# A change to a kernel

A Trainium2 kernel in Tile for eight cores. Each change is traced through the code before it is run; then its result is given, and at the end why.

## The inputs

From the reference program:

~~~python
kernel_name = 'mk_adaln_d1_jaxref_r8_c2e7fd'
_drawn_inputs = setup_float32
def setup_float32(seed: int=0):
    np.random.seed(seed)
    _w = jnp.asarray
    def _L0_attn_setup():
        import jax, jax.numpy as jnp
        import numpy as np
        B, L, C = (2, 512, 128)
        H, WIN = (16, 128)
        D = C // H
        key = jax.random.key(0)
        ks = jax.random.split(key, 9)
        s = 0.02
        return {'x': jax.random.normal(ks[0], (B, L, C), jnp.float32), 'wq': jax.random.normal(ks[1], (C, C), jnp.float32) * s, 'bq': jnp.zeros((C,), jnp.float32), 'wk': jax.random.normal(ks[2], (C, C), jnp.float32) * s, 'bk': jnp.zeros((C,), jnp.float32), 'wv': jax.random.normal(ks[3], (C, C), jnp.float32) * s, 'bv': jnp.zeros((C,), jnp.float32), 'wo': jax.random.normal(ks[4], (C, C), jnp.float32) * s, 'bo': jnp.zeros((C,), jnp.float32)}
    _L0_attn_in = _L0_attn_setup()
    def _L0_ffn_setup():
        import jax, jax.numpy as jnp
        import numpy as np
        W_SCALE = 0.02
        TOP_K = 2
        key = jax.random.key(0)
        ks = jax.random.split(key, 5)
        B, S, H, I, E = (2, 128, 128, 512, 8)
        return {'x': jax.random.normal(ks[0], (B, S, H), dtype=jnp.float32), 'gate': jax.random.normal(ks[1], (H, E), dtype=jnp.float32) * W_SCALE, 'experts_w1': jax.random.normal(ks[2], (E, H, I), dtype=jnp.float32) * W_SCALE, 'experts_w2': jax.random.normal(ks[3], (E, I, H), dtype=jnp.float32) * W_SCALE, 'experts_w3': jax.random.normal(ks[4], (E, H, I), dtype=jnp.float32) * W_SCALE}
    _L0_ffn_in = _L0_ffn_setup()
    _L0_c = _w((lambda *s: np.random.randn(*s).astype(np.float32) * 0.05)(8, 128))
    _L0_wmod = _w((lambda *s: np.random.randn(*s).astype(np.float32) * 0.05)(128, 6 * 128) * 128 ** (-0.5))
    _d = {'L0_attn_x': _L0_attn_in['x'], 'L0_attn_wq': _L0_attn_in['wq'], 'L0_attn_bq': _L0_attn_in['bq'], 'L0_attn_wk': _L0_attn_in['wk'], 'L0_attn_bk': _L0_attn_in['bk'], 'L0_attn_wv': _L0_attn_in['wv'], 'L0_attn_bv': _L0_attn_in['bv'], 'L0_attn_wo': _L0_attn_in['wo'], 'L0_attn_bo': _L0_attn_in['bo'], 'L0_ffn_gate': _L0_ffn_in['gate'], 'L0_ffn_experts_w1': _L0_ffn_in['experts_w1'], 'L0_ffn_experts_w2': _L0_ffn_in['experts_w2'], 'L0_ffn_experts_w3': _L0_ffn_in['experts_w3'], 'L0_c': _L0_c, 'L0_wmod': _L0_wmod}
    _x0 = _d['L0_attn_x']
    _d['L0_attn_x'] = jax.random.normal(jax.random.fold_in(jax.random.key(0), 1), (8, 256, 128), dtype=_x0.dtype)
    del _x0
    return _d
def setup_float32(seed=0):
    import zlib
    import numpy as np
    out = dict(_drawn_inputs(seed))
    spreads = {'L0_attn_bq': (0.0, 0.8),
     'L0_attn_bk': (0.0, 0.8),
     'L0_attn_bv': (0.0, 0.8),
     'L0_attn_bo': (0.0, 0.323)}
    factors = {'L0_attn_wq': 8.0,
     'L0_attn_wk': 8.0,
     'L0_attn_wv': 8.0,
     'L0_attn_wo': 8.0,
     'L0_ffn_gate': 8.0,
     'L0_ffn_experts_w1': 8.0,
     'L0_ffn_experts_w2': 8.0,
     'L0_ffn_experts_w3': 8.0}
    for name, (base, spread) in spreads.items():
        noise = np.random.default_rng([zlib.crc32(name.encode()), seed]).standard_normal(out[name].shape)
        drawn = base * np.exp(spread * noise) if base else spread * noise
        out[name] = jnp.asarray(drawn.astype(out[name].dtype))
    for name, factor in factors.items():
        out[name] = (out[name] * factor).astype(out[name].dtype)
    return out
def setup_inputs():
    return {k: jnp.asarray(v).astype(jnp.bfloat16) for k, v in setup_float32(0).items()}
~~~

## The kernel

This version passes the check below.

~~~python
from contextlib import ExitStack
import ml_dtypes
import numpy as np
import concourse.bass as bass
import concourse.tile as tile
from concourse import mybir
from concourse.libnrt import PhysicalAddress, get_dma_mask_from_physical, logical_to_physical_core_id
dt = mybir.dt
BF, F16, F32 = dt.bfloat16, dt.float16, dt.float32
AF = mybir.ActivationFunctionType
OP = mybir.AluOpType
SAFE = 1e-30
ALL = ("core_a", "core_b", "hbm")
def input_shard_spec():
    return {"L0_attn_x": (ALL, None, None), "L0_c": (ALL, None)}
C_ID, C_MJ, C_ON, C_MM, C_LO, C_N = 0, 128, 132, 260, 516, 772
def _consts():
    t = np.zeros((128, C_N), np.float32)
    i = np.arange(128)
    t[:, C_ID:C_ID + 128] = np.eye(128)
    for j in range(4):
        t[:, C_ON + 32 * j + 8 * j:C_ON + 32 * j + 8 * j + 8] = 1.0
        t[:, C_MJ + j] = (i % 32) // 8 == j
    t[:, C_MM:C_MM + 128] = i[:, None] <= i[None, :]
    t[:, C_MM + 128:C_MM + 256] = i[:, None] >= i[None, :]
    t[:, C_LO:C_LO + 128] = i[:, None] >= i[None, :]
    t[:, C_LO + 128:C_LO + 256] = i[:, None] <= i[None, :]
    t[64:, C_MM:C_MM + 64] = t[64:, C_MM + 192:C_MM + 256]
    t[:, C_MM:C_MM + 256] = (t[:, C_MM:C_MM + 256] - 1.0) * 1e38
    return t.astype(ml_dtypes.bfloat16)
def _counts():
    q = np.arange(256)
    r = np.concatenate([np.zeros(256), np.where(q < 128, 128 - q, q - 127)])
    return r[None].astype(ml_dtypes.bfloat16)
def kernel(tc: tile.TileContext, ins: dict, outs: list) -> None:
    nc = tc.nc
    V, S, G, T = nc.vector, nc.scalar, nc.gpsimd, nc.tensor
    out = outs[0]
    I = {k[3:]: v[:] for k, v in ins.items()}
    cdram = nc.inline_tensor(_consts(), name="ktable")
    sdram = nc.inline_tensor(np.repeat(np.eye(128, 4), 128, axis=1).astype(ml_dtypes.bfloat16), name="kselect")
    ndram = nc.inline_tensor(_counts(), name="kcounts")
    with ExitStack() as st:
        sb = st.enter_context(tc.tile_pool(name="sb", bufs=1))
        pp = st.enter_context(tc.tile_pool(name="pp", bufs=1, space=bass.MemoryType.PSUM))
        def t_(name, shape, d=F32):
            return sb.tile(shape, d, name=name)
        def bank(name, shape):
            return pp.tile(shape, F32, name=name, tag="bank", bufs=7)
        every = [t_("every%d" % t, [128, 8, 128], BF) for t in range(2)]
        okall = t_("okall", [128, 8, 1], BF)
        far = [nc.dram_tensor("far%d" % t, [8, 16, 1024], BF) for t in range(2)]
        cc = st.enter_context(tc.collective(replica_groups=[list(range(8))], shared_outs=[e[:] for e in every] + [okall[:]] + [f[:, :, :] for f in far], sems=5))
        st.enter_context(tc.manual_schedule())
        col = lambda a: a.rearrange("(k o) -> k o", o=1)
        row = lambda a: a.rearrange("(o k) -> o k", o=1)
        xi = t_("xi", [128, 2, 128], BF)
        nc.sync.dma_start(xi[:], I["attn_x"].rearrange("b (p t) c -> p (b t) c", t=2))
        ccol = t_("ccol", [128, 1], BF)
        nc.sync.dma_start(ccol[:], I["c"].rearrange("o k -> k o"))
        wmod = t_("wmod", [128, 768], BF)
        nc.sync.dma_start(wmod[:], I["wmod"])
        kt = t_("kt", [128, C_N], BF)
        nc.sync.dma_start(kt[:], cdram[:, :])
        wqkv = t_("wqkv", [128, 4, 128], BF)
        for i, n in enumerate(("wk", "wq", "wv")):
            nc.sync.dma_start(wqkv[:, i], I["attn_" + n])
        bcol = t_("bcol", [128, 2], BF)
        for i, n in enumerate(("bk", "bq")):
            nc.sync.dma_start(bcol[:, i:i + 1], col(I["attn_" + n]))
        bvrow = t_("bvrow", [1, 128], BF)
        nc.sync.dma_start(bvrow[:], row(I["attn_bv"]))
        cnt = t_("cnt", [1, 512], BF)
        nc.sync.dma_start(cnt[:], ndram[:, :])
        bocol = t_("bocol", [128, 1], BF)
        nc.sync.dma_start(bocol[:], col(I["attn_bo"]))
        nc.sync.dma_start(wqkv[:, 3], I["attn_wo"])
        xs = t_("xs", [128, 2, 128], BF)
        nc.sync.dma_start(xs[:], I["attn_x"].rearrange("b (t p) c -> p (b t) c", t=2))
        gate = t_("gate", [128, 8], BF)
        nc.sync.dma_start(gate[:], I["ffn_gate"])
        w1 = t_("w1", [128, 8, 512], BF)
        w3 = t_("w3", [128, 8, 512], BF)
        w2 = t_("w2", [128, 8, 4, 128], BF)
        for e in range(0, 8, 4):
            r, r2 = slice(e, e + 4), slice(4 - e, 8 - e)
            nc.sync.dma_start(w2[:, r2], I["ffn_experts_w2"][r2].rearrange("e (p q) h -> p e q h", q=4))
            nc.sync.dma_start(w1[:, r], I["ffn_experts_w1"][r].rearrange("e h i -> h e i"))
            nc.sync.dma_start(w3[:, r], I["ffn_experts_w3"][r].rearrange("e h i -> h e i"))
        sel = t_("sel", [128, 512], BF)
        nc.sync.dma_start(sel[:], sdram[:, :])
        warm = t_("warm", [128, 512], BF)
        V.memset(warm[:], 0.0)
        mhalf = t_("mhalf", [128, 2])
        V.memset(mhalf[:], -0.5)
        onesr = t_("onesr", [1, 256], BF)
        V.memset(onesr[:], 1.0)
        onesb = t_("onesb", [128, 128], BF)
        G.memset(onesb[:], 1.0)
        vm = t_("vm", [128, 2, 4 * 136], BF)
        G.memset(vm[:], 0.0)
        rwb = t_("rwb", [128, 128], BF)
        G.memset(rwb[:], 0.0)
        io = t_("io", [128, 8])
        G.iota(io[:], pattern=[[1, 8]], base=0, channel_multiplier=0, allow_small_or_imprecise_dtypes=True)
        pnd = pp.tile([128, 2, 256], F32, name="pnd", tag="nd", bufs=1)
        def dummy(n, w=256):
            for _ in range(n):
                T.matmul(pnd[:].rearrange("p a q -> p (a q)")[:, 0:w], lhsT=warm[:, 0:128], rhs=warm[:, 0:w], start=True, stop=True)
        dummy(13)
        def warm_up(n, dst, w=128):
            for _ in range(n):
                T.matmul(dst, lhsT=warm[:, 0:128], rhs=warm[:, 0:w], start=True, stop=True, skip_group_check=True)
        def rsqrt(mv, n):
            rs = t_("rs", [128, n])
            V.tensor_scalar(out=rs[:], in0=mv[:, 0:n, 1], scalar1=1e-5, scalar2=None, op0=OP.add)
            G.tensor_tensor(out=rs[:], in0=rs[:], in1=mhalf[:, 0:n], op=OP.pow)
            return rs
        def normed(src, mv, k, rs):
            hn = t_("hn", [128, 128], F16)
            V.tensor_scalar(out=hn[:], in0=src, scalar1=mv[:, k, 0:1], scalar2=rs[:, k:k + 1], op0=OP.subtract, op1=OP.mult)
            return hn
        sb_tile = sb.tile
        uid = [0]
        def t_(name, shape, d=F32):
            uid[0] += 1
            return sb_tile(shape, d, name="%s_%d" % (name, uid[0]))
        mv1 = t_("mv1", [128, 2, 2])
        s61 = t_("s61", [128, 2, 6])
        for t in range(2):
            V.bn_stats(s61[:, t], xi[:, t])
        c2 = t_("c2", [128, 1])
        V.tensor_scalar(out=c2[:], in0=ccol[:], scalar1=0.5, scalar2=None, op0=OP.mult)
        for t in range(2):
            V.bn_aggr(mv1[:, t], s61[:, t])
        rs1 = rsqrt(mv1, 2)
        th = t_("th", [128, 1])
        S.activation(th[:], ccol[:], AF.Tanh, scale=0.5)
        scf = t_("scf", [128, 1], F16)
        V.scalar_tensor_tensor(out=scf[:], in0=th[:], scalar=1.0, in1=c2[:], op0=OP.add, op1=OP.mult)
        pm = bank("pm", [128, 6])
        for i in range(6):
            T.matmul(pm[:, i:i + 1], lhsT=wmod[:, 128 * i:128 * i + 128], rhs=scf[:], start=True, stop=True)
        dummy(3)
        mod = t_("mod", [128, 6])
        V.tensor_copy(out=mod[:], in_=pm[:])
        hn1 = [normed(xi[:, t], mv1, t, rs1) for t in range(2)]
        V.tensor_scalar(out=mod[:, 1::3], in0=mod[:, 1::3], scalar1=1.0, scalar2=None, op0=OP.add)
        idf = t_("idf", [128, 128])
        S.copy(idf[:], kt[:, C_ID:C_ID + 128])
        mj = t_("mj", [128, 4])
        S.mul(mj[:], kt[:, C_MJ:C_MJ + 4], float(1.0 / np.sqrt(8.0)))
        bqk = t_("bqk", [128, 2])
        G.tensor_copy(out=bqk[:], in_=bcol[:])
        hT = t_("hT", [128, 256], F16)
        kT = t_("kT", [128, 256], F16)
        qm = t_("qm", [128, 4, 256], F16)
        pts = [bank("pt", [128, 128]) for t in range(2)]
        for t in range(2):
            T.matmul(pts[t][:], lhsT=hn1[t][:], rhs=kt[:, C_ID:C_ID + 128], start=True, stop=True)
        hTv = hT[:].rearrange("c (p t) -> c t p", t=2)
        V.tensor_scalar(out=hTv[:, 0], in0=pts[0][:], scalar1=mod[:, 1:2], scalar2=mod[:, 0:1], op0=OP.mult, op1=OP.add)
        S.activation(hTv[:, 1], pts[1][:], AF.Identity, scale=mod[:, 1:2], bias=mod[:, 0:1])
        ex = t_("ex", [128, 4, 4, 2, 4, 64], BF)
        rden = t_("rden", [128, 256])
        aT = t_("aT", [128, 256], F16)
        QR = [slice(64 * w, 64 * w + 64) for w in range(4)]
        def bias(w):
            tl = [bank("ps", [128, 2, 4, 64]) for g in range(4)]
            for g in range(4):
                T.matmul(tl[g][:, 1], lhsT=kt[:, C_ID:C_ID + 128],
                         rhs=kt[:, C_MM + 64 * w:C_MM + 64 * w + 64].rearrange("p (o q) -> p o q", o=1).to_broadcast([128, 4, 64]),
                         start=True, stop=False, skip_group_check=True)
            return tl
        def score(w, tl=None):
            qb = w // 2
            if w == 3:
                tl = [bank("ps", [128, 4, 64]) for _ in range(4)]
                for g in range(4):
                    pr = slice(32 * g, 32 * g + 32)
                    T.matmul(tl[g][:], lhsT=kT[pr, 128:256], rhs=qm[pr, :, QR[3]], start=True, stop=True, skip_group_check=True)
                return tl
            tl = tl or bias(w)
            for g in range(4):
                pr = slice(32 * g, 32 * g + 32)
                T.matmul(tl[g][:, 0], lhsT=kT[pr, 128 * qb:128 * qb + 128], rhs=qm[pr, :, QR[w]], start=False, stop=True,
                         skip_group_check=True)
            for g in range(4):
                pr = slice(32 * g, 32 * g + 32)
                if w == 0:
                    T.matmul(tl[g][0:64, 1], lhsT=kT[pr, 128:192], rhs=qm[pr, :, QR[0]], start=False, stop=True, skip_group_check=True,
                             tile_position=(32 * g, 0))
                    T.matmul(tl[g][64:128, 1], lhsT=kT[pr, 64:128], rhs=qm[pr, :, QR[3]], start=False, stop=True, skip_group_check=True,
                             tile_position=(32 * g, 64))
                else:
                    kb = 1 - qb
                    T.matmul(tl[g][:, 1], lhsT=kT[pr, 128 * kb:128 * kb + 128], rhs=qm[pr, :, QR[w]], start=False, stop=True,
                             skip_group_check=True)
            return tl
        def exps(w, tl):
            if w == 3:
                for g in range(4):
                    S.activation(ex[:, 3, g, 0], tl[g][:], AF.Exp)
                return
            for g in range(4):
                S.activation(ex[:, w, g], tl[g][:], AF.Exp)
        def av(qs, sl, kp, kb, qw, stop):
            n = len(qs)
            r = slice(64 * qs[0], 64 * qs[0] + 64 * n)
            for j in range(4):
                for k in range(2):
                    for g in range(4):
                        lh = vm[kp, kb, 128 * j + 32 * g:128 * j + 32 * g + 32] if k == 0 else kt[kp, C_ON + 32 * j:C_ON + 32 * j + 32]
                        T.matmul(pnd[32 * g:32 * g + 32, k, r], lhsT=lh, rhs=ex[kp, qw:qw + n, g, sl, j], start=False,
                                 stop=stop and j == 3, skip_group_check=True, tile_position=(kp.start, 32 * g))
        KA, KL, KH = slice(0, 128), slice(0, 64), slice(64, 128)
        tl1 = bias(1)
        def proj_in(i):
            p = bank("pi", [128, 256])
            T.matmul(p[:], lhsT=wqkv[:, i], rhs=hT[:], start=True, stop=True)
            return p
        def qmask(t, lo, hi):
            n = hi - lo
            V.scalar_tensor_tensor(out=qm[:, :, 128 * t + lo:128 * t + hi],
                                   in0=pq[:, 128 * t + lo:128 * t + hi].rearrange("c (o q) -> c o q", o=1).to_broadcast([128, 4, n]),
                                   scalar=bqk[:, 1:2], in1=mj[:].rearrange("c (j o) -> c j o", o=1).to_broadcast([128, 4, n]),
                                   op0=OP.add, op1=OP.mult)
        gc = t_("gc", [128, 3])
        sg2 = t_("sg2", [128, 2])
        ga2 = mod[:, 2::3]
        V.tensor_scalar(out=sg2[:], in0=ga2, scalar1=0.0, scalar2=2.0, op0=OP.is_ge, op1=OP.mult)
        V.tensor_scalar(out=sg2[:], in0=sg2[:], scalar1=1.0, scalar2=None, op0=OP.subtract)
        V.tensor_tensor(out=gc[:, 0:2], in0=ga2, in1=sg2[:], op=OP.mult)
        V.scalar_tensor_tensor(out=gc[:, 0:2], in0=gc[:, 0:2], scalar=0.25, in1=sg2[:], op0=OP.max, op1=OP.mult)
        pk = proj_in(0)
        S.activation(kT[:], pk[:], AF.Identity, bias=bqk[:, 0:1])
        pq = proj_in(1)
        qmask(0, 64, 128)
        qmask(0, 0, 64)
        qmask(1, 64, 128)
        dg = t_("dg", [128, 3, 128], F16)
        G.tensor_tensor(out=gc[:, 2:3], in0=gc[:, 0:1], in1=bocol[:], op=OP.mult)
        def diag():
            V.tensor_tensor(out=dg[:], in0=kt[:, C_ID:C_ID + 128].rearrange("p (o c) -> p o c", o=1).to_broadcast([128, 3, 128]),
                            in1=gc[:].rearrange("p (b o) -> p b o", o=1).to_broadcast([128, 3, 128]), op=OP.mult)
        def norm_a(lo, hi):
            r = slice(lo, hi)
            V.reciprocal(rden[:, r], pnd[:, 1, r])
            V.tensor_tensor(out=aT[:, r], in0=pnd[:, 0, r], in1=rden[:, r], op=OP.mult)
        def value():
            pv = pnd[:, 0].rearrange("p (b c) -> p b c", b=2)
            for kb in range(2):
                T.matmul(pv[:, kb], lhsT=hT[:, 128 * kb:128 * kb + 128], rhs=wqkv[:, 2], start=True, stop=False)
                T.matmul(pv[:, kb], lhsT=onesr[:, 0:128], rhs=bvrow[:], start=False, stop=True)
            for kb in range(2):
                V.tensor_copy(
                    out=vm[:, kb].rearrange("p (j x) -> p j x", x=136)[:, :, 0:128].rearrange("p j (g y) -> p j g y", y=32)[:, :, :, 0:8],
                    in_=pv[:, kb].rearrange("p (g j d) -> p j g d", g=4, j=4))
        exps(1, score(1, tl1))
        diag()
        value()
        qmask(1, 0, 64)
        exps(0, score(0))
        pg = bank("pg", [128, 256])
        T.matmul(pg[:], lhsT=onesb[:], rhs=dg[:, 0:2].rearrange("p a c -> p (a c)"), start=True, stop=True)
        gg = t_("gg", [128, 2, 128])
        V.tensor_copy(out=gg[:].rearrange("p a c -> p (a c)"), in_=pg[:])
        gbb = t_("gbb", [128, 128], BF)
        G.tensor_copy(out=gbb[:], in_=gg[:, 1])
        wog = t_("wog", [128, 128], F16)
        G.tensor_tensor(out=wog[:], in0=wqkv[:, 3], in1=gg[:, 0], op=OP.mult)
        gatef = t_("gatef", [128, 8])
        G.tensor_copy(out=gatef[:], in_=gate[:])
        T.matmul(pnd[:].rearrange("p a q -> p (a q)"), lhsT=onesr[:, 0:128], rhs=cnt[:], start=True, stop=False, skip_group_check=True)
        av([1], 1, KA, 1, 1, False)
        av([1], 0, KA, 0, 1, True)
        norm_a(64, 128)
        exps(2, score(2))
        w2g = t_("w2g", [128, 4, 4, 128], BF)
        def scale_w2(e, h):
            r = slice(2 * h, 2 * h + 2)
            G.tensor_tensor(out=w2g[:, e - 4, r], in0=w2[:, e, r],
                            in1=gbb[:].rearrange("p (o c) -> p o c", o=1).to_broadcast([128, 2, 128]), op=OP.mult)
        for h in range(4):
            scale_w2(4 + h // 2, h % 2)
        h2b = [t_("h2b", [128, 128], BF) for t in range(2)]
        h2f = [t_("h2f", [128, 128]) for t in range(2)]
        x2 = [t_("x2", [128, 128]) for t in range(2)]
        rwt = [t_("rwt", [128, 8]) for t in range(2)]
        def proj(t):
            py = bank("py", [128, 512])
            if t == 0:
                warm_up(1, py[:], 512)
            T.matmul(py[:, 0:128], lhsT=kt[:, C_ID:C_ID + 128], rhs=xs[:, t], start=True, stop=False)
            T.matmul(py[:, 0:128], lhsT=onesb[:], rhs=dg[:, 2], start=False, stop=False)
            T.matmul(py[:, 0:128], lhsT=aT[:, 128 * t:128 * t + 128], rhs=wog[:], start=False, stop=True)
            return py[:, 0:128]
        def resid_steps(t, py, into):
            s6 = t_("s6", [128, 6])
            V.bn_stats(s6[:], py)
            if t == 1:
                S.activation(x2[t][:], py, AF.Copy)
            yield
            mv = t_("mv", [128, 1, 2])
            V.bn_aggr(mv[:, 0], s6[:])
            yield
            into.extend([py if t == 0 else x2[t][:], mv, rsqrt(mv, 1)])
        def resid(t, py):
            into = []
            for _ in resid_steps(t, py, into):
                pass
            return into
        def norm2(t, src, mv, rs):
            hn = t_("hn", [128, 128])
            V.tensor_scalar(out=hn[:], in0=src, scalar1=mv[:, 0, 0:1], scalar2=rs[:, 0:1], op0=OP.subtract, op1=OP.mult)
            if t == 0:
                S.activation(x2[t][:], src, AF.Copy)
            return hn
        def h2_steps(t, hn):
            pt = bank("pt", [128, 512])
            if t == 0:
                warm_up(1, pt[:], 512)
            T.transpose(pt[:, 0:128], hn[:], idf[:])
            yield
            if t == 0:
                V.tensor_scalar(out=h2b[t][:], in0=pt[:, 0:128], scalar1=mod[:, 4:5], scalar2=mod[:, 3:4], op0=OP.mult, op1=OP.add)
                S.activation(h2f[t][:], pt[:, 0:128], AF.Identity, scale=mod[:, 4:5], bias=mod[:, 3:4])
            else:
                V.tensor_scalar(out=h2f[t][:], in0=pt[:, 0:128], scalar1=mod[:, 4:5], scalar2=mod[:, 3:4], op0=OP.mult, op1=OP.add)
            yield
            if t == 1:
                V.tensor_copy(out=h2b[t][:], in_=h2f[t][:])
        def h2(t, hn):
            for _ in h2_steps(t, hn):
                pass
        def route_steps(t, into):
            pl = bank("pl", [128, 8])
            mx, mi = t_("mx", [128, 8]), t_("mi", [128, 8], dt.uint32)
            dm, mif = t_("dm", [128, 1]), t_("mif", [128, 2])
            pick, sm, df = t_("pick", [128, 2, 8]), t_("sm", [128, 8]), t_("df", [128, 8])
            T.matmul(pl[:], lhsT=h2f[t][:], rhs=gatef[:], start=True, stop=True)
            yield
            V.max(mx[:], pl[:])
            yield
            V.max_index(mi[:], mx[:], pl[:])
            G.tensor_copy(out=mif[:], in_=mi[:, 0:2])
            for i in range(2):
                G.tensor_scalar(out=pick[:, i], in0=io[:], scalar1=mif[:, i:i + 1], scalar2=0.5, op0=OP.is_equal, op1=OP.mult)
            G.tensor_tensor(out=sm[:], in0=pick[:, 0], in1=pick[:, 1], op=OP.add)
            G.tensor_tensor(out=df[:], in0=pick[:, 1], in1=pick[:, 0], op=OP.subtract)
            yield
            V.tensor_tensor(out=dm[:], in0=mx[:, 1:2], in1=mx[:, 0:1], op=OP.subtract)
            into.extend([dm, sm, df])
        def route(t):
            into = []
            for _ in route_steps(t, into):
                pass
            return into
        def squash(dm, sm, df):
            S.activation(dm[:], dm[:], AF.Tanh, scale=0.5)
        def weigh(t, dm, sm, df):
            V.scalar_tensor_tensor(out=rwt[t][:], in0=df[:], scalar=dm[:], in1=sm[:], op0=OP.mult, op1=OP.add)
        res = [t_("res", [128, 128], BF) for t in range(2)]
        hid = {}
        h2r = t_("h2r", [128, 4, 128], BF)
        def rows_b(dm, sm, df):
            V.scalar_tensor_tensor(out=rwb[:, 0:4], in0=df[:, 4:8], scalar=dm[:], in1=sm[:, 4:8], op0=OP.mult, op1=OP.add)
        def rows_t():
            rwr = t_("rwr", [128, 128], BF)
            p = bank("prt", [128, 128])
            T.matmul(p[:], lhsT=rwb[:], rhs=kt[:, C_ID:C_ID + 128], start=True, stop=True)
            S.copy(rwr[:], p[:])
            return rwr
        def rows_pe(rwr):
            p = bank("prw", [128, 4, 128])
            for e in range(4):
                T.matmul(p[:, e], lhsT=sel[:, 128 * e:128 * e + 128], rhs=rwr[:], start=True, stop=True)
            return p
        def rows(p):
            V.tensor_tensor(out=h2r[:], in0=p[:], in1=h2f[1][:].rearrange("p (o c) -> p o c", o=1).to_broadcast([128, 4, 128]), op=OP.mult)
        def up_pe(t, e):
            ps = [bank("pu", [128, 4, 128]) for _ in range(2)]
            for p, w in zip(ps, (w1, w3)):
                for q in range(4):
                    T.matmul(p[:, q], lhsT=w[:, e].rearrange("h (p q) -> h q p", q=4)[:, q],
                             rhs=h2r[:, e - 4] if w is w3 and t == 1 and e >= 4 else h2b[t][:], start=True, stop=True)
            return ps
        sgs = {}
        def halves(t, e):
            return [slice(0, 2), slice(2, 4)] if t == 1 and e >= 6 else [slice(0, 4)]
        def silu(t, e, ps):
            sgs[t, e] = sb.tile([128, 4, 128], BF, name="sg", tag="sg", bufs=3)
            for r in halves(t, e):
                S.activation(sgs[t, e][:, r], ps[0][:, r], AF.Silu)
        def mult(t, e, ps):
            h = sb.tile([128, 4, 128], BF, name="hid", tag="hid", bufs=6)
            for r in halves(t, e):
                V.tensor_tensor(out=h[:, r], in0=sgs[t, e][:, r], in1=ps[1][:, r], op=OP.mult)
            hid[t, e] = h
        acc = [t_("acc", [128, 128]) for t in range(2)]
        last = {}
        def down_pe(t, e):
            if t == 1 and e >= 4:
                if e == 4:
                    last["po"] = bank("po", [128, 128])
                po = last["po"]
                for q in range(4):
                    T.matmul(po[:], lhsT=hid[t, e][:, q], rhs=w2g[:, e - 4, q], start=e == 4 and q == 0, stop=e == 7 and q == 3,
                             skip_group_check=True)
                return po
            po = bank("po", [128, 128]) if e % 2 == 0 else pp.tile([128, 128], F32, name="po", tag="nd", bufs=1)
            for q in range(4):
                T.matmul(po[:], lhsT=hid[t, e][:, q], rhs=w2[:, e, q], start=q == 0, stop=q == 3)
            return po
        def down_add(t, e, po):
            rw = rwt[t][:, e:e + 1]
            if t == 1 and e >= 4:
                if e == 7:
                    V.tensor_tensor(out=res[t][:], in0=po[:], in1=x2[t][:], op=OP.add)
                return
            if e == 0:
                S.activation(acc[t][:], po[:], AF.Copy, scale=rw)
                return
            eo = sb.tile([128, 128], F32, name="eo", tag="eo", bufs=3)
            S.activation(eo[:], po[:], AF.Copy, scale=rw)
            if t == 1 and e == 3:
                G.tensor_tensor(out=eo[:], in0=eo[:], in1=gg[:, 1], op=OP.mult)
                G.tensor_tensor(out=x2[t][:], in0=eo[:], in1=x2[t][:], op=OP.add)
                return
            G.tensor_tensor(out=acc[t][:], in0=eo[:], in1=acc[t][:], op=OP.add)
            if t == 1 and e == 2:
                total(1)
        def down(t, e):
            down_add(t, e, down_pe(t, e))
        def total(t):
            G.tensor_tensor(out=acc[t][:], in0=acc[t][:], in1=gg[:, 1], op=OP.mult)
            G.tensor_tensor(out=(res if t == 0 else x2)[t][:], in0=acc[t][:], in1=x2[t][:], op=OP.add)
        av([0], 0, KA, 0, 0, False)
        av([0], 1, KL, 1, 0, True)
        tl3 = score(3)
        exps(3, tl3)
        norm_a(0, 64)
        py0 = proj(0)
        tb = t_("tb", [1, 1])
        S.activation(tb[:], ex[0:1, 3, 3, 0, 3, 63:64], AF.Silu)
        st0 = resid(0, py0)
        av([2], 1, KA, 0, 2, False)
        av([3], 1, KH, 0, 0, False)
        av([2, 3], 0, KA, 1, 2, True)
        hn0 = norm2(0, *st0)
        V.reciprocal(rden[:, 128:192], pnd[:, 1, 128:192])
        h2(0, hn0)
        V.reciprocal(rden[:, 192:256], pnd[:, 1, 192:256])
        V.tensor_tensor(out=aT[:, 128:256], in0=pnd[:, 0, 128:256], in1=rden[:, 128:256], op=OP.mult)
        for h in range(4, 6):
            scale_w2(4 + h // 2, h % 2)
        okt = t_("okt", [128, 256], BF)
        G.tensor_scalar(out=okt[:], in0=rden[:], scalar1=SAFE, scalar2=None, op0=OP.is_ge)
        for h in range(6, 8):
            scale_w2(4 + h // 2, h % 2)
        seq = [(t, e) for t in range(2) for e in range(8)]
        incs = []
        ups = {}
        def ship(t):
            for arm in tc.SwitchCoreId([mybir.EngineType.Pool, mybir.EngineType.SP], n=256):
                rank = arm.logical % 8
                to = [logical_to_physical_core_id(arm.logical - rank + r, arm.node_id_4, trn_type="TRN2") for r in range(8)]
                pa = PhysicalAddress.from_phys(to[0], node_id=arm.node_id_4)
                cc.remote_dma(far[t][rank, :, :], res[t][:], remote_sem=cc.sems[t], pid=pa.pnc, routing_id=pa.rid,
                              dma_engine_mask=get_dma_mask_from_physical(to[rank], to[0]))
                if rank == 0:
                    cc.wait_inc(cc.sems[t], sum(bin(get_dma_mask_from_physical(c, to[0])).count("1") for c in to), acquire=[far[t][:, :, :]])
                    nc.sync.dma_start(out[:, 128 * t:128 * t + 128].rearrange("b (i j) h -> i b (j h)", i=16),
                                      far[t][:, :, :].rearrange("r i x -> i r x"))
        go = lambda it: next(it, None)
        r0, r1, st1 = [], [], []
        pos = {}
        before = {n: [n - 3] for n in range(3, 12)}
        after = {12: [9], 13: [10, 11], 15: [12]}
        adds = {n: before.get(n, []) + after.get(n, []) for n in range(16)}
        adds[3], adds[4] = [], [0, 1]
        for n, (t, e) in enumerate(seq):
            for m in before.get(n, ()):
                pos[m] = down_pe(*seq[m])
            u = up_pe(t, e)
            silu(t, e, u)
            if n == 10:
                prw = rows_pe(rwr)
            if n == 5:
                h21 = h2_steps(1, hn1)
                go(h21)
            for m in after.get(n, ()):
                pos[m] = down_pe(*seq[m])
            if n == 0:
                u0 = u
                route0 = route_steps(0, r0)
                go(route0)
            elif n == 1:
                resid1 = resid_steps(1, proj(1), st1)
                go(route0)
                mult(*seq[0], u0)
                go(resid1)
                go(route0)
                go(route0)
                go(resid1)
                mult(t, e, u)
                go(resid1)
            elif n == 2:
                mult(t, e, u)
                hn1 = norm2(1, *st1)
                squash(*r0)
                weigh(0, *r0)
            elif n == 3:
                mult(t, e, u)
            elif n == 5:
                go(h21)
                mult(t, e, u)
            elif n == 6:
                route1 = route_steps(1, r1)
                go(route1)
                go(route1)
                go(h21)
                go(route1)
                go(route1)
                mult(t, e, u)
            elif n == 7:
                squash(*r1)
                mult(t, e, u)
            elif n == 8:
                rows_b(*r1)
                weigh(1, *r1)
                mult(t, e, u)
            elif n == 10:
                rows(prw)
                mult(t, e, u)
            else:
                mult(t, e, u)
            if n == 9:
                rwr = rows_t()
            for m in adds[n]:
                down_add(*seq[m], pos[m])
            if n == 5:
                pf = bank("pf", [128, 1])
                for i in range(2):
                    T.matmul(pf[:], lhsT=okt[:, 128 * i:128 * i + 128], rhs=onesb[:, 0:1], start=i == 0, stop=i == 1)
                okc = t_("okc", [128, 1], BF)
                S.activation(okc[:], pf[:], AF.Copy)
            if n == 6:
                incs.append(cc.remote_dma_broadcast_einops(okall[:], okc[:], remote_sem=cc.sems[2], repeat="R p f -> S p R f"))
            if n == 10:
                total(0)
                ship(0)
        down(*seq[13])
        cc.wait_inc(cc.sems[2], incs[0], acquire=[okall[:]])
        pt = bank("ptot", [128, 8])
        T.matmul(pt[:], lhsT=onesb[:], rhs=okall[:].rearrange("p r f -> p (r f)"), start=True, stop=True)
        oks, tot = t_("oks", [1, 8]), t_("tot", [1, 1])
        S.activation(oks[:], pt[0:1, :], AF.Copy, accum_out=tot[:])
        bad = t_("bad", [1, 1], dt.int32)
        S.activation(bad[:], tot[:], AF.Copy, scale=-1.0, bias=float(8 * 128 * 256))
        down(*seq[14])
        down(*seq[15])
        ship(1)
        redo = nc.values_load(bad[0:1, 0:1], min_val=0, max_val=8 * 128 * 256)
        with tc.If(redo != 0):
            big = t_("big", [128, 2, 256])
            V.memset(big[:], 0.0)
            V.tensor_scalar(out=big[:, 0, 128:256], in0=kt[:, C_LO:C_LO + 128], scalar1=-1.0, scalar2=1e38, op0=OP.add, op1=OP.mult)
            V.tensor_scalar(out=big[:, 1, 0:128], in0=kt[:, C_LO + 128:C_LO + 256], scalar1=-1.0, scalar2=1e38, op0=OP.add, op1=OP.mult)
            idb = kt[:, C_ID:C_ID + 128]
            npad = t_("npad", [128, 2])
            pn = bank("pn", [128, 2])
            for b in range(2):
                T.matmul(pn[:, b:b + 1], lhsT=cnt[0:1, 256 + 128 * b:384 + 128 * b], rhs=onesr[0:1, 0:1], start=True, stop=True)
            V.tensor_copy(out=npad[:], in_=pn[:])
            for b in range(2):
                at = t_("at", [128, 128])
                for h in range(0, 16, 2):
                    g, j = divmod(h, 4)
                    pr = slice(32 * g, 32 * g + 32)
                    sc = bank("sc", [128, 2, 256])
                    for i in range(2):
                        T.matmul(sc[:, i], lhsT=qm[pr, j + i, 128 * b:128 * b + 128], rhs=kT[pr, :], start=True, stop=True)
                    ss = sb.tile([128, 2, 256], F32, name="ss", tag="ss", bufs=2)
                    V.tensor_tensor(out=ss[:], in0=sc[:], in1=big[:, b:b + 1].to_broadcast([128, 2, 256]), op=OP.add)
                    st4 = sb.tile([128, 4, 2], F32, name="st4", tag="st4", bufs=2)
                    V.tensor_reduce(out=st4[:, 0], in_=ss[:], op=OP.max, axis=mybir.AxisListType.X)
                    V.tensor_scalar(out=st4[:, 0], in0=st4[:, 0], scalar1=0.0, scalar2=-1.0, op0=OP.max, op1=OP.mult)
                    pb = sb.tile([128, 2, 256], BF, name="pb", tag="pb", bufs=2)
                    for i in range(2):
                        S.activation(pb[:, i], ss[:, i], AF.Exp, bias=st4[:, 0, i:i + 1], accum_out=st4[:, 1, i:i + 1])
                    S.activation(st4[:, 2], st4[:, 0], AF.Exp)
                    V.scalar_tensor_tensor(out=st4[:, 3], in0=st4[:, 2], scalar=npad[:, b:b + 1], in1=st4[:, 1], op0=OP.mult, op1=OP.add)
                    V.reciprocal(st4[:, 3], st4[:, 3])
                    tp = bank("tp", [128, 4, 128])
                    for i in range(4):
                        T.matmul(tp[:, i], lhsT=pb[:].rearrange("p i (k c) -> p (i k) c", k=2)[:, i], rhs=idb, start=True, stop=True)
                    pT = sb.tile([128, 4, 128], BF, name="pT", tag="pT", bufs=2)
                    V.tensor_copy(out=pT[:], in_=tp[:])
                    ov = bank("ov", [128, 2, 8])
                    for i in range(4):
                        c = 136 * (j + i // 2) + 32 * g
                        T.matmul(ov[:, i // 2], lhsT=pT[:, i], rhs=vm[:, i % 2, c:c + 8], start=i % 2 == 0, stop=i % 2 == 1)
                    V.tensor_tensor(out=at[:, 8 * h:8 * h + 16].rearrange("p (i d) -> p i d", i=2), in0=ov[:],
                                    in1=st4[:, 3].rearrange("p (i o) -> p i o", o=1).to_broadcast([128, 2, 8]), op=OP.mult)
                ta = bank("ta", [128, 128])
                T.transpose(ta[:], at[:], idf[:])
                V.tensor_copy(out=aT[:, 128 * b:128 * b + 128], in_=ta[:])
            h2w = t_("h2w", [128, 2, 128], BF)
            for t in range(2):
                hn = norm2(t, *resid(t, proj(t)))
                h2(t, hn)
                G.tensor_copy(out=h2w[:, t], in_=h2b[t][:])
                r = route(t)
                squash(*r)
                weigh(t, *r)
            rows_b(*r)
            rows(rows_pe(rows_t()))
            h2s = t_("h2s", [128, 4, 2, 128], BF)
            for e in range(4):
                G.tensor_copy(out=h2s[:, e, 0], in_=h2w[:, 0])
                G.tensor_copy(out=h2s[:, e, 1], in_=h2r[:, e])
            for e in range(8):
                sg = sb.tile([128, 4, 256], BF, name="sgw", tag="sgw", bufs=2)
                hw = sb.tile([128, 4, 256], BF, name="hidw", tag="hidw", bufs=2)
                for k in range(2):
                    ps = [bank("pw", [128, 2, 256]) for _ in range(2)]
                    for p, w in zip(ps, (w1, w3)):
                        for q in range(2):
                            T.matmul(p[:, q], lhsT=w[:, e].rearrange("h (p q) -> h q p", q=4)[:, 2 * k + q],
                                     rhs=(h2s[:, e - 4] if w is w3 and e >= 4 else h2w[:]).rearrange("p t c -> p (t c)"),
                                     start=True, stop=True)
                    S.activation(sg[:, 2 * k:2 * k + 2], ps[0][:], AF.Silu)
                    V.tensor_tensor(out=hw[:, 2 * k:2 * k + 2], in0=sg[:, 2 * k:2 * k + 2], in1=ps[1][:], op=OP.mult)
                for t in range(2):
                    hid[t, e] = hw[:, :, 128 * t:128 * t + 128]
                    down(t, e)
            total(0)
            incs = [cc.remote_dma_broadcast_einops(every[t][:], res[t][:], remote_sem=cc.sems[t + 3], repeat="R p f -> S p R f")
                    for t in range(2)]
            for t in range(2):
                cc.wait_inc(cc.sems[t + 3], incs[t], acquire=[every[t][:]])
                nc.sync.dma_start(out[:, 128 * t:128 * t + 128].rearrange("b p h -> p b h"), every[t][:])
~~~

## The check

Each version is built for the chip and then run in the instruction-level simulator with its race detector on. The run must end, and the outputs must be finite and agree with the reference within bounds. A version can fail by a data race, a semaphore race, a deadlock, NaN or inf, wrong values, a read of memory that it has not written, or a refusal by the build. The simulator fills memory that was never written with NaN and refuses most reads of bytes that still belong to an earlier tile. Tile gives a tile its slot at its first write; tiles of one tag take their slots in the order in which the code first writes them, while other ready work may be reordered; a deadlock over slots is found when the kernel is built.

## Change 1, to the kernel above

~~~diff
--- before.py
+++ after.py
@@ -318,9 +318,9 @@
             return hn
         def h2_steps(t, hn):
             pt = bank("pt", [128, 512])
+            T.transpose(pt[:, 0:128], hn[:], idf[:])
             if t == 0:
-                warm_up(1, pt[:], 512)
-            T.transpose(pt[:, 0:128], hn[:], idf[:])
+                warm_up(1, pt[:, 128:512], 384)
             yield
             if t == 0:
                 V.tensor_scalar(out=h2b[t][:], in0=pt[:, 0:128], scalar1=mod[:, 4:5], scalar2=mod[:, 3:4], op0=OP.mult, op1=OP.add)
@@ -448,15 +448,9 @@
         av([3], 1, KH, 0, 0, False)
         av([2, 3], 0, KA, 1, 2, True)
         hn0 = norm2(0, *st0)
-        V.reciprocal(rden[:, 128:192], pnd[:, 1, 128:192])
         h2(0, hn0)
-        V.reciprocal(rden[:, 192:256], pnd[:, 1, 192:256])
-        V.tensor_tensor(out=aT[:, 128:256], in0=pnd[:, 0, 128:256], in1=rden[:, 128:256], op=OP.mult)
+        norm_a(128, 256)
         for h in range(4, 6):
-            scale_w2(4 + h // 2, h % 2)
-        okt = t_("okt", [128, 256], BF)
-        G.tensor_scalar(out=okt[:], in0=rden[:], scalar1=SAFE, scalar2=None, op0=OP.is_ge)
-        for h in range(6, 8):
             scale_w2(4 + h // 2, h % 2)
         seq = [(t, e) for t in range(2) for e in range(8)]
         incs = []
@@ -498,13 +492,13 @@
             elif n == 1:
                 resid1 = resid_steps(1, proj(1), st1)
                 go(route0)
+                go(route0)
+                go(route0)
                 mult(*seq[0], u0)
                 go(resid1)
-                go(route0)
-                go(route0)
                 go(resid1)
-                mult(t, e, u)
                 go(resid1)
+                mult(t, e, u)
             elif n == 2:
                 mult(t, e, u)
                 hn1 = norm2(1, *st1)
@@ -512,6 +506,8 @@
                 weigh(0, *r0)
             elif n == 3:
                 mult(t, e, u)
+                okt = t_("okt", [128, 256], BF)
+                G.tensor_scalar(out=okt[:], in0=rden[:], scalar1=SAFE, scalar2=None, op0=OP.is_ge)
             elif n == 5:
                 go(h21)
                 mult(t, e, u)
~~~

### Trace

1. Hunks, in order.
 - `h2_steps`: the transpose into `pt[:, 0:128]` now comes before the warm-up, which for t=0 writes `pt[:, 128:512]` with w=384 (tag "bank").
 - Tail of attention: the two split reciprocals and the product become `norm_a(128, 256)` after `h2(0, hn0)`; `okt` and its `G.tensor_scalar` leave; of the two loops over `scale_w2`, a single header `for h in range(4, 6):` stays with a single body.
 - n == 1: two `go(route0)` move ahead of `mult(*seq[0], u0)`; `mult(t, e, u)` moves behind the last `go(resid1)`.
 - n == 3: `okt` and its compare are issued here on `G`.

2. Can the later warm-up destroy the transposed block? The bank is 512 fp32 wide and `pt[:, 128:512]` is 384 columns, matching `warm[:, 0:384]`. It has start=True, which clears written-bits across the whole 2 KiB bank. The Trainium skill's PSUM page says that only bits are cleared and the bytes of unwritten columns keep their data. No later matmul accumulates into columns 0:128, so `pt[:, 0:128]` stays readable.

3. Could VectorE or ScalarE read that bank while the 384-column matmul still writes it? The readers are `V.tensor_scalar(out=h2b[t][:], in0=pt[:, 0:128]...` and `S.activation(h2f[t][:]...`. All are accesses to one tile, and Tile serializes two engines on one bank within a tensor even where columns are disjoint. The warm-up is traced before both reads, so they wait. For t=1 there is no warm-up and nothing changes.

4. Does `norm_a(128, 256)` cover the same bytes? `V.reciprocal(rden[:, r], pnd[:, 1, r])` writes 128:256, then the product writes `aT[:, 128:256]`. The old pair 128:192 and 192:256 is the same span. `pnd` is complete after `av([2, 3], 0, KA, 1, 2, True)`. Only one tensor input of the product is PSUM; `rden` is SBUF. `aT` is next read by `proj(1)` at n == 1, later in the code. Sound.

5. Which values of h does `scale_w2` now receive? Its write is `w2g[:, e - 4, r]` with r = 2h:2h+2.
 - First loop, `for h in range(4)`: h=0,1 give e=4, both halves; h=2,3 give e=5, both halves. These fill `w2g[:, 0]` and `w2g[:, 1]`.
 - Remaining loop, `range(4, 6)`: h=4 gives e=6 half 0, h=5 gives e=6 half 1, filling `w2g[:, 2]`.
 - h=6 and h=7 gave e=7, `w2g[:, 3, 0:2]` and `w2g[:, 3, 2:4]`. Their header was deleted with `okt`, and the kept body belongs to the 4-to-6 header.

6. Does another line write `w2g[:, 3]`? The tile is `w2g = t_("w2g", [128, 4, 4, 128], BF)`, without a memset, in contrast to `vm` and `rwb`. Its only writer is `scale_w2`. The n == 3 hunk adds back only `okt`. The hunk offsets agree with that: the second hunk loses six lines and the third starts at 492 for 498, so no hidden loop was added. Those 4*128 bf16, 1024 bytes a partition, are never written.

7. Who reads them? `down_pe(1, e)` for e >= 4 uses `rhs=w2g[:, e - 4, q]`. For e=4,5,6 the index is 0,1,2, all written. `down(*seq[15])` is (1, 7): four matmuls read `w2g[:, 3, q]`, q = 0..3, the first at q=0. They accumulate into the shared `last["po"]`, then `V.tensor_tensor(out=res[t][:], in0=po[:], in1=x2[t][:]` and `ship(1)` carry it into `out`. This path is unconditional, outside `tc.If`. The filled NaN would reach columns of the second half of `out`.

8. Does the n == 1 reorder stop the kernel earlier? `route0` has had one go at n == 0; the three now issued perform max, max_index with the picks, and the dm subtraction, so `r0` is complete before `squash(*r0)` at n == 2. `resid1` still gets three goes before `norm2(1, *st1)`. No PSUM tile's first write moves. Each mult still follows its own silu, and nothing ahead of `mult(*seq[0], u0)` needs its result or waits for a slot that it frees, so no cycle over slots arises.

9. Is `okt` legal at n == 3? `rden` columns 0:64, 64:128 and 128:256 are all written earlier, it lies in SBUF as GpSimd needs, and its first reader is the `pf` matmul at n == 5. That use is ordered.

10. Weighing: every schedule meets the (1, 7) matmul reading a slab with no producer; nothing earlier is expected to fail. The same event would show as NaN downstream, but the read of unwritten `w2g[:, 3]` comes first. The forecast is a failure by reading memory never written.

Verdict before the run: it reads memory that it has not written, or goes out of bounds (chance of passing: 2 in 100).

### Result

The version read memory that it had not written, or went out of bounds.

~~~text
concourse.bass_interp.WorkerFailure: Worker process crashed during simulation: 1 (exit code 1), 2 (exit code 1), 3 (exit code 1), 4 (exit code 1), 5 (exit code 1), 6 (exit code 1), 7 (exit code 1), 8 (exit code 1)
Worker 1 raised RuntimeError: Attempt to read data for sbuf tensor w2g_26_388 (id: 56) accessed memory that's uninitialized
(The other workers' errors are in this exception's `raised`, and on stderr.)
~~~

## Trying a fix

Steps 5 to 7 found this fault: the tensor `w2g_26_388` of the message is the tile `w2g`, and its unwritten part is `w2g[:, 3]`, read for (1, 7). The repair has to supply h=6 and h=7 to `scale_w2`; the surviving loop header is the place, since `okt` was all that stood between the two loops.

~~~diff
--- before.py
+++ after.py
@@ -451,5 +451,5 @@
         h2(0, hn0)
         norm_a(128, 256)
-        for h in range(4, 6):
+        for h in range(4, 8):
             scale_w2(4 + h // 2, h % 2)
         seq = [(t, e) for t in range(2) for e in range(8)]
~~~

With `range(4, 8)` the calls reach e=6 and e=7, both halves, so all four slabs of `w2g` are written before `down_pe(1, 4)` to `down_pe(1, 7)`. No tile is added and no slot moves. The remaining risk is a second fault hidden by the first, in the `n == 1` order, the later `okt` or the warm-up behind the transpose; steps 2, 3, 8 and 9 hold, so that risk weighs little. Chance of passing: 90 in 100.

The patched version passed the check.

The run confirms that h = 6 and h = 7 were all that this check lacked; the patched version was not run on a chip. The patch cures the fault: `w2g[:, 3]` now gets its product before (1, 7) reads it. It gives up no part of the change. A second loop, `for h in range(6, 8):`, after the first would mend it as well. No run tested the other hunks one by one.

## Why change 1 failed

The check's own rule decides the case: memory never written may as a rule not be read. Before the change, the loop `for h in range(6, 8):` protected the read, since `w2g` has no memset and no other writer. The arm under `redo` calls `down(t, e)` for (1, 7) too and relies on the same slab.

A chip would be harmed too (not run): the matmuls would add products of leftover SBUF bytes into `po`, and `res[1]` and `out` would be wrong with nothing raised by the code.

The trace in hindsight. The forecast before the first run was right. Steps 5 to 7 decided it, and they hold, their numbers included.

The patched version keeps the reordered warm-up, `norm_a(128, 256)`, the n == 1 order and the late `okt`, so its pass shows that these hunks together, the subject of steps 2, 3, 4, 8 and 9, meet the check in the simulator. The failing run stopped on `w2g`; of these steps it shows that the version was built, so that no deadlock over slots arose, as step 8 says.

To carry over. When loops that fill slabs of one tile are merged or one is deleted, list every index that the remaining writers of the tile fill and check that every index a later read uses is among them.
